# A change to a kernel

A Trainium2 kernel in raw Bass. Each change is traced through the code before it is run; then its result is given, and at the end why.

## The inputs

The reference program's inputs, by name, type and shape:

~~~text
x: float32 [3125, 256]
src: int32 [50000]
dst: int32 [50000]
L0_gnn_Wq: float32 [256, 256]
L0_gnn_Wk: float32 [256, 256]
L0_gnn_Wv: float32 [256, 256]
L0_gnn_O_w: float32 [256, 256]
L0_gnn_O_b: float32 [256]
L0_gnn_ln1_w: float32 [256]
L0_gnn_ln1_b: float32 [256]
L0_gnn_f1_w: float32 [256, 512]
L0_gnn_f1_b: float32 [512]
L0_gnn_f2_w: float32 [512, 256]
L0_gnn_f2_b: float32 [256]
L0_gnn_ln2_w: float32 [256]
L0_gnn_ln2_b: float32 [256]
L0_gnn_gru_w_ih: float32 [256, 768]
L0_gnn_gru_w_hh: float32 [256, 768]
L0_gnn_gru_b_ih: float32 [768]
L0_gnn_gru_b_hh: float32 [768]
L0_ffn_Wg: float32 [8, 256]
L0_ffn_bg: float32 [8]
L0_ffn_W1: float32 [8, 1024, 256]
L0_ffn_b1: float32 [8, 1024]
L0_ffn_W2: float32 [8, 256, 1024]
L0_ffn_b2: float32 [8, 256]
~~~

## The kernel

This version passes the check below. Parts that the changes do not touch are left out, as marked.

~~~python
import concourse.bass as bass
from concourse import mybir
from contextlib import ExitStack
F32 = mybir.dt.float32
I32 = mybir.dt.int32
U32 = mybir.dt.uint32
F32R = mybir.dt.float32r
ALU = mybir.AluOpType
ACT = mybir.ActivationFunctionType
AX = mybir.AxisListType
P = 128
NODES, EDGES, D = 3125, 50000, 256
HEADS = 8
DH = D // HEADS
TILES = -(-NODES // P)
NPAD = TILES * P
KC = D // P
SLOTS = 3
GE = 4
BATCHES = -(-EDGES // (SLOTS * GE * P))
GROUPS = BATCHES * SLOTS
COLS = GROUPS * GE
EPS = 1e-5
TILE_BITS = TILES.bit_length()
TILE_MAX = 1 << TILE_BITS
WINDOW = 2 * P
AT_MORE = SLOTS * TILE_BITS
BATCH_BITS = BATCHES.bit_length()
AHEAD = 2
X_LOADS = 5
PARTS = 2
PRODUCTS = ((0, 1), (1, 0), (0, 0))
# ... lines 33 to 39 stand in the diff
        psum = lambda name, shape: ctx.enter_context(nc.psum_tensor("attn_" + name, shape, F32))
        ident = keep["ident"]
        wqkv = sb("wqkv", [P, KC, 3 * D])
# ... lines 43 to 48 left out
        prob = sb("prob", [P, SLOTS, HEADS, HEADS])
# ... lines 50 to 57 left out
        qkv_ps = psum("qkv_ps", [P, SLOTS, 2, 512])
        x_loaded = [sem(f"x_loaded_{n}") for n in range(X_LOADS)]
        w_loaded, id_loaded = sem("w_loaded"), sem("id_loaded")
        var_ready, std_ready = sem("var_ready"), sem("std_ready")
        norm_ready, xnT_done, xnT_copied = sem("norm_ready"), sem("xnT_done"), sem("xnT_copied")
        qkv_done, qkv_copied = sem("qkv_done"), sem("qkv_copied")
        shifted, exped, prob_ready = sem("shifted"), sem("exped"), sem("prob_ready")
# ... lines 65 to 72 stand in the diff
                step(t, t, t)
            loops = TILES // SLOTS - 2
            with eng.Fori(0, loops) as k:
# ... lines 76 to 80 left out
        def _(sp):
            for n in range(X_LOADS):
                part = slice(n * X_TILES, (n + 1) * X_TILES)
                sp.dma_start(X[:, part, :], x_in[:, part, :]).then_inc(x_loaded[n], 16)
            sp.dma_start(ident[:, :], ins["ident"]).then_inc(id_loaded, 16)
            sp.dma_start(wqkv[:, :, :], w_in).then_inc(w_loaded, 16)
            sp.dma_start(keep["O_b"][:, :], ins["O_b"]).then_inc(bias_loaded, 16)
            def store(t, slot, n):
                sp.wait_ge(x1_ready, t + 1)
# ... lines 90 to 96 stand in the diff
            nc.vector.memset(keep["eps"][:, :], EPS)
            for n in range(X_LOADS):
                dve.wait_ge(x_loaded[n], 16)
                for t in range(n * X_TILES, (n + 1) * X_TILES):
                    nc.vector.bn_stats(stats[:, t, :], X[:, t, :])
# ... lines 102 to 108 left out
            def norm(t, slot, n):
# ... lines 110 to 112 left out
                nc.vector.tensor_scalar(xn[:, slot, :], X[:, bass.ds(t, 1), :].rearrange("p a d -> p (a d)"),
                                        moments[:, bass.ds(t, 1), 0:1].rearrange("p a d -> p (a d)"), rstd[:, bass.ds(t, 1)],
                                        ALU.subtract, ALU.mult).then_inc(norm_ready, 1)
            def step(t, slot, n):
# ... lines 117 to 121 left out
                shape = [P, HEADS, HEADS, DH]
# ... lines 123 to 133 left out
                nc.vector.tensor_tensor(s, s, bcast(greatest[:, :], 2, [P, HEADS, HEADS]), ALU.subtract).then_inc(shifted, 1)
            def normalize(t, slot):
# ... lines 136 to 140 left out
                nc.vector.tensor_tensor(prob[:, slot, :, :], prob[:, slot, :, :], bcast(total[:, :], 2, [P, HEADS, HEADS]),
                                        ALU.mult).then_inc(prob_ready, 1)
            norm(0, 0, 0)
            norm(1, 1, 1)
            over_tiles(dve, step)
            normalize(TILES - 1, (TILES - 1) % SLOTS)
# ... lines 147 to 158 stand in the diff
            def copy_qkv(t, slot, n):
                act.wait_ge(qkv_done, t + 1)
# ... lines 161 to 163 left out
                nc.scalar.activation(qkv[:, slot, 0:D], qkv_ps[:, slot, 0, 0:D], ACT.Copy, scale=float(DH) ** -0.5)
                nc.scalar.activation(qkv[:, slot, D:half], qkv_ps[:, slot, 0, D:half], ACT.Copy)
                nc.scalar.activation(qkv[:, slot, half:], qkv_ps[:, slot, 1, 0:half], ACT.Copy)
                act.drain().then_inc(qkv_copied, 1)
            def keep_x1(t):
                act.wait_ge(x1_summed, t + 1)
                nc.scalar.activation(X1[:, bass.ds(t, 1), :].rearrange("p a d -> p (a d)"), x1_ps[:, 0:D], ACT.Copy).then_inc(x1_ready, 1)
# ... lines 171 to 189 left out
        def _(pe):
            pe.wait_ge(id_loaded, 16)
            pe.wait_ge(w_loaded, 16)
            def transpose_xn(t, slot, n):
                pe.wait_ge(norm_ready, t + 1)
                if n:
                    pe.wait_ge(xnT_copied, t)
                for c in range(KC):
                    mm = nc.tensor.transpose(xnT_ps[:, c * P:(c + 1) * P], xn[:, slot, c * P:(c + 1) * P], ident[:, :])
                mm.then_inc(xnT_done, 1)
            def project(t, slot, n):
                pe.wait_ge(xnT_copied, t + 1)
                if n >= SLOTS:
                    pe.wait_ge(qkv_copied, t - SLOTS + 1)
                for half in range(2):
                    for c in range(KC):
                        mm = nc.tensor.matmul(qkv_ps[:, slot, half, 0:3 * D // 2], xnT[:, slot, c, :],
                                              wqkv[:, c, half * 3 * D // 2:(half + 1) * 3 * D // 2],
                                              start=(c == 0), stop=(c == KC - 1))
                mm.then_inc(qkv_done, 1)
            def sum_values(t, slot, n):
# ... lines 211 to 213 left out
                for g in range(HEADS):
                    mm = nc.tensor.matmul(x1_ps[:, 0:D], ident[:, :], vprod[:, slot, g, :], start=(g == 0), stop=(g == HEADS - 1))
                mm.then_inc(x1_summed, 1)
# ... lines 217 to 230 left out
        def _(pool):
            def keep_xn(t, slot, n):
                pool.wait_ge(norm_ready, t + 1)
                nc.gpsimd.tensor_tensor(tile_of(XN, t), xn[:, slot, :], keep["O_b"][:, :], ALU.add).then_inc(xn_kept, 1)
            pool.wait_ge(bias_loaded, 16)
            keep_xn(0, 0, 0)
            keep_xn(1, 1, 1)
            def step(t, slot, n):
                if n + 2 < TILES:
                    keep_xn(t + 2, (slot + 2) % SLOTS, n + 2)
                pool.wait_ge(prob_ready, t + 1)
                if n >= SLOTS:
                    pool.wait_ge(x1_summed, t - SLOTS + 1)
                shape = [P, HEADS, HEADS, DH]
                v = qkv[:, slot, 2 * D:3 * D].rearrange("p (g d) -> p g d", g=HEADS)
                nc.gpsimd.tensor_tensor(vprod[:, slot, :, :].rearrange("p g (h d) -> p g h d", h=HEADS),
                                        bcast(prob[:, slot, :, :].rearrange("p h g -> p g h"), 3, shape),
                                        bcast(v, 2, shape), ALU.mult).then_inc(vprod_ready, 1)
            over_tiles(pool, step)
# ... lines 250 to 252 left out
def load_kept(eng, names, ins, keep, loaded):
    for name, shape in names.items():
        whole = tuple(slice(None) for _ in shape)
        eng.dma_start(keep[name][whole], ins[name]).then_inc(loaded, 16)
    eng.wait_ge(loaded, 16 * len(names))
def pipeline(eng, count, slots, stages, warmup=0):
    span = max(lag for _, lag in stages)
    start = -(-(span + warmup + slots) // slots) * slots
    loops = (count - 1 - warmup - start) // slots
    def step(i, n):
        for work, lag in stages:
            if 0 <= n - lag < count:
                work(i - lag, (n - lag) % slots, n - lag)
    for i in range(start):
        step(i, i)
    with eng.Fori(0, loops) as k:
        for h in range(slots):
            step(k * slots + start + h, start + h)
    for i in range(start + loops * slots, count + span):
        step(i, i)
def tile_of(array, t):
    return array[:, bass.ds(t, 1), :].rearrange("p a d -> p (a d)")
def graph_phase(nc, X, XN, X1, S, x1_dram, ins, keep):
    FC = 2 * D // P
    with ExitStack() as ctx:
        sb = lambda name, shape, dt=F32: ctx.enter_context(nc.sbuf_tensor("graph_" + name, shape, dt))
        sem = lambda name: ctx.enter_context(nc.semaphore("graph_" + name))
        psum = lambda name, shape: ctx.enter_context(nc.psum_tensor("graph_" + name, shape, F32))
# ... lines 281 to 301 left out
        last = sb("last", [P, TILES])
        index = sb("index", [P, SLOTS, GE], I32)
        rows = sb("rows", [P, SLOTS, GE, D])
# ... lines 305 to 338 left out
        index_made, index_seen = sem("index_made"), sem("index_seen")
# ... lines 340 to 351 left out
        block = ctx.enter_context(nc.Block())
# ... lines 353 to 374 left out
                def part(k):
                    for work, lag in parts[k]:
                        if 0 <= n - lag < TILES:
                            work(i - lag, (n - lag) % SLOTS, n - lag)
# ... lines 379 to 400 left out
        def _(sp):
            sp.dma_start(dst[:, :], ins["dst"]).then_inc(dst_loaded, 16)
            sp.dma_start(src[:, :], ins["src"]).then_inc(src_loaded, 16)
            load_kept(sp, GNN_KEPT, ins, keep, kept_loaded)
        @block.gpsimd
        def _(pool):
            nc.gpsimd.iota(iota_w[:, :], [[1, WINDOW]], base=0, channel_multiplier=0, allow_small_or_imprecise_dtypes=True)
            nc.gpsimd.iota(iota_more[:, :], [[WINDOW, 1 + TILES // 2]], base=0, channel_multiplier=0, allow_small_or_imprecise_dtypes=True)
            pool.drain().then_inc(iota_made, 1)
            pool.wait_ge(ends_made, 1)
            nc.gpsimd.partition_all_reduce(ends_all[:, :, :].rearrange("p a g -> p (a g)"), ends[:, :, :].rearrange("p a g -> p (a g)"),
                                           P, bass.bass_isa.ReduceOp.max).then_inc(ends_reduced, 1)
            pool.wait_ge(src_loaded, 16)
            def gather(g, slot, n):
                if n >= SLOTS:
                    pool.wait_ge(group_summed, g - SLOTS + 1)
                nc.gpsimd.tensor_copy(index[:, slot, :], src[:, bass.ds(g * GE, GE)]).then_inc(index_made, 1)
                pool.wait_ge(index_made, g + 1)
                pool.sem_inc(index_seen, 1)
                for j in range(GE):
                    nc.gpsimd.indirect_dma_start(out=rows[:, slot, j, :], out_offset=None, in_=x1_dram,
                                                 in_offset=bass.IndirectOffsetOnAxis(ap=index[:, slot, j:j + 1].bitcast(U32), axis=0)).then_inc(rows_loaded[slot], 16)
            pipeline(pool, GROUPS, SLOTS, [(gather, 0)])
# ... lines 424 to 583 left out
        def _(act):
            def copy_attnT(t, slot, n):
# ... lines 586 to 588 left out
                nc.scalar.activation(attnT[:, :, :].rearrange("p c n -> p (c n)"), turned_ps[:, 0:D], ACT.Copy).then_inc(attnT_copied, 1)
# ... lines 590 to 592 left out
            def copy_h1T(t, slot, n):
# ... lines 594 to 596 left out
                nc.scalar.activation(h1T[:, slot, :, :].rearrange("p c n -> p (c n)"), turned_ps[:, 0:D], ACT.Copy).then_inc(h1T_copied, 1)
# ... lines 598 to 607 left out
            def copy_h2T(t, slot, n):
# ... lines 609 to 611 left out
                nc.scalar.activation(h2T[:, slot, :, :].rearrange("p c n -> p (c n)"), turned_ps[:, 0:D], ACT.Copy).then_inc(h2T_copied, 1)
# ... lines 613 to 627 left out
        def _(pe):
            def sum_window(slot, done):
# ... lines 630 to 633 left out
                mm.then_inc(done, 1)
# ... lines 635 to 638 left out
            def general(g, slot, b):
                _, more, before = unpack(pe, g)
                first_window(g, slot, b)
                with pe.If(more > 0):
                    with pe.Fori(0, more) as j:
                        pe.wait_ge(more_onehot, before + j + 1)
# ... lines 645 to 658 left out
            def transpose(source, made, done, user):
                def stage(t, slot, n):
                    whole = source[:, slot, :] if len(source.shape) == 3 else source
                    pe.wait_ge(made, t + 1)
                    turned_free(t, n, user)
                    for c in range(KC):
                        mm = nc.tensor.transpose(turned_ps[:, c * P:(c + 1) * P], whole[:, c * P:(c + 1) * P], ident[:, :])
                    mm.then_inc(done, 1)
# ... lines 667 to 672 left out
            def project(t, slot, n):
# ... lines 674 to 678 left out
                for c in range(KC):
                    mm = nc.tensor.matmul(out_ps[:, 0, :], attnT[:, c, :], keep["O_w"][:, c, :], start=(c == 0), stop=(c == KC - 1))
                mm.then_inc(attn_out_done, 1)
            def by_feature(ps, weights, chunks, first, hT, slot):
                for k in range(chunks):
                    for c in range(KC):
                        mm = nc.tensor.matmul(ps[:, k, :], weights[:, c, first + k * P:first + (k + 1) * P], hT[:, slot, c, :],
# ... lines 686 to 692 left out
            def down(t, slot, n):
# ... lines 694 to 698 left out
                for k in range(FC):
                    mm = nc.tensor.matmul(out_ps[:, 1, :], fT[:, slot, k, :], keep["f2_w"][:, k, :], start=(k == 0), stop=(k == FC - 1))
                mm.then_inc(f_out_done, 1)
# ... lines 702 to 714 left out
EXPERTS, HIDDEN, TOP = 8, 1024, 2
HC = HIDDEN // P
# ... lines 717 to 723 stand in the diff
    def __init__(self, nc, ctx, w1_in, w2_in):
        sb = lambda name, shape: ctx.enter_context(nc.sbuf_tensor(name, shape, F32))
# ... lines 726 to 751 stand in the diff
        psum = lambda name, shape: ctx.enter_context(nc.psum_tensor("route_" + name, shape, F32))
        ident, wg, bg = keep["ident"], keep["wg"], keep["bg"]
# ... lines 754 to 760 left out
        cand = sb("cand", [P, TILES, EXPERTS])
        chosen = sb("chosen", [P, TOP, TILES, EXPERTS])
        either = sb("either", [P, TILES, EXPERTS])
        best = sb("best", [P, TOP, TILES])
        top = sb("top", [P, TILES])
        ratio = sb("ratio", [P, TILES])
        scan = sb("scan", [P, 2, TILES, EXPERTS])
# ... lines 768 to 774 stand in the diff
        number = sb("number", [P, EXPERTS])
# ... lines 776 to 799 stand in the diff
                nc.vector.bn_stats(stats[:, t, :], X[:, t, :])
            dve.drain()
# ... lines 802 to 807 left out
            def norm(t, slot, n):
                if n >= SLOTS:
                    dve.wait_ge(xnT_copied, t - SLOTS + 1)
                nc.vector.tensor_scalar(xn[:, slot, :], tile_of(X, t), moments[:, bass.ds(t, 1), 0:1].rearrange("p a d -> p (a d)"),
                                        rstd[:, bass.ds(t, 1)], ALU.subtract, ALU.mult).then_inc(norm_made, 1)
# ... lines 813 to 837 left out
            nc.vector.tensor_tensor(ratio[:, :], best[:, 1, :], best[:, 0, :], ALU.subtract).then_inc(margin_made, 1)
# ... lines 839 to 869 left out
            nc.vector.tensor_copy(groups[:, EXPERTS:2 * EXPERTS], starts[:, now, :])
            nc.vector.tensor_scalar(starts[:, now, :], starts[:, now, :], float(SROWS), None, ALU.mult)
            dve.drain()
            nc.vector.tensor_tensor(rank[:, :, :], rank[:, :, :], bcast(starts[:, now, :], 1, full), ALU.add)
            dve.drain()
            for c in range(TOP):
                nc.vector.tensor_tensor(cand[:, :, :], rank[:, :, :], chosen[:, c, :, :], ALU.mult)
# ... lines 877 to 901 stand in the diff
            nc.scalar.activation(std[:, :], moments[:, :, 1:2].rearrange("p t a -> p (t a)"), ACT.Sqrt, bias=keep["eps"][:, 0:1]).then_inc(std_made, 1)
            def copy(t, slot, n):
                act.wait_ge(xnT_done, t + 1)
                if n >= SLOTS:
                    act.wait_ge(gate_done, t - SLOTS + 1)
                nc.scalar.activation(tile_of(XN, t), xn[:, slot, :], ACT.Copy)
                nc.scalar.activation(xnT[:, slot, :, :].rearrange("p c n -> p (c n)"), xnT_ps[:, 0:D], ACT.Copy).then_inc(xnT_copied, 1)
# ... lines 909 to 914 stand in the diff
                pe.wait_ge(norm_made, t + 1)
                if n:
                    pe.wait_ge(xnT_copied, t)
                for c in range(KC):
                    mm = nc.tensor.transpose(xnT_ps[:, c * P:(c + 1) * P], xn[:, slot, c * P:(c + 1) * P], ident[:, :])
                mm.then_inc(xnT_done, 1)
            def score(t, slot, n):
                pe.wait_ge(xnT_copied, t + 1)
                for c in range(KC):
                    mm = nc.tensor.matmul(gate_ps[:, bass.ds(t * EXPERTS, EXPERTS)], xnT[:, slot, c, :], wg[:, c, :], start=(c == 0), stop=(c == KC - 1))
                mm.then_inc(gate_done, 1)
            pe.wait_ge(kept_loaded, 16 * len(MOE_KEPT))
            pipeline(pe, TILES, SLOTS, [(transpose, 0), (score, 1)])
            pe.wait_ge(either_made, 1)
# ... lines 929 to 959 stand in the diff
        psum = lambda name, shape: ctx.enter_context(nc.psum_tensor("moe_" + name, shape, F32))
        ident, b1, b2 = keep["ident"], keep["b1"], keep["b2"]
        w1, w2 = weights.w1, weights.w2
        x = sb("x", [P, SG, D])
        xT = sb("xT", [P, PARTS, KC, SROWS])
        hT_whole = sb("hT_whole", [P, HC, SROWS])
        hT = sb("hT", [P, PARTS, HC, SROWS])
        y = sb("y", [P, SG, D])
        HB = 4
        h_ps = psum("h_ps", [P, HB, 512])
        xT_ps = psum("xT_ps", [P, KC, SROWS])
        y_ps = psum("y_ps", [P, SG, D])
# ... lines 972 to 978 stand in the diff
            count = eng.value_load(groups[0:1, bass.ds(e, 1)], min_val=1, max_val=MAX_SG)
# ... lines 980 to 1029 stand in the diff
                with pe.Fori(0, count) as j:
                    q = before + j
                    pe.wait_ge(xT_copied, q + 1)
                    for k in range(HC):
                        if k >= HB:
                            pe.wait_ge(h_made, q * HC + k - HB + 1)
                        for c in range(KC):
                            for a, b in PRODUCTS:
                                mm = nc.tensor.matmul(h_ps[:, k % HB, 0:SROWS], w1[:, slot, a, c, k * P:(k + 1) * P].bitcast(F32R), xT[:, b, c, :].bitcast(F32R),
                                                      start=(c == 0 and (a, b) == PRODUCTS[0]), stop=(c == KC - 1 and (a, b) == PRODUCTS[-1]))
                        mm.then_inc(h_done, 1)
                    transpose(q + 1)
                    for i in range(SG):
                        for k in range(HC):
                            if i == 0:
                                pe.wait_ge(h_split, q * HC + k + 1)
                            for a, b in PRODUCTS:
                                mm = nc.tensor.matmul(y_ps[:, i, :], hT[:, a, k, i * P:(i + 1) * P].bitcast(F32R), w2[:, slot, b, k, :].bitcast(F32R),
# ... lines 1048 to 1053 stand in the diff
        def _(act):
# ... lines 1055 to 1061 stand in the diff
                    for k in range(HC):
                        act.wait_ge(h_done, q * HC + k + 1)
                        nc.scalar.activation(hT_whole[:, k, :], h_ps[:, k % HB, 0:SROWS], ACT.Relu, bias=b1[:, bass.ds(e * HC + k, 1)]).then_inc(h_made, 1)
                    copy_xT(q + 1)
                    act.wait_ge(h_split, q * HC + HC)
            copy_xT(0)
            over_experts(act, expert)
        @block.vector
        def _(dve):
# ... lines 1071 to 1077 stand in the diff
                    for k in range(HC):
                        dve.wait_ge(h_made, q * HC + k + 1)
                        nc.vector.tensor_copy(hT[:, 0, k, :].bitcast(F32R), hT_whole[:, k, :])
                        dve.drain()
# ... lines 1082 to 1148 stand in the diff
        for name, shape in MOE_KEPT.items():
# ... lines 1150 to 1158 stand in the diff
           L0_ffn_W2, L0_ffn_b2):
    import numpy as np
    import concourse.bacc as bacc
    from concourse.bass_utils import run_bass_kernel_spmd as run
    def by_tile(a):
        return np.asarray(a).reshape(-1, P, a.shape[-1]).transpose(1, 0, 2)
# ... lines 1165 to 1186 left out
    ins = {name[3:]: nc.dram_tensor(name, a.shape, mybir.dt.from_np(a.dtype), kind="ExternalInput").ap() for name, a in arrays.items()}
    out = nc.dram_tensor("out", [NPAD, D], F32, kind="ExternalOutput").ap()
    build_program(nc, ins, out)
    result = run(nc, [arrays], core_ids=[0])
    return result.results[0]["out"][:NODES]
~~~

## The check

Each version is built for the chip and then run in the instruction-level simulator with its race detector on. The run must end, and the outputs must be finite and agree with the reference within bounds. A version can fail by a data race, a semaphore race, a deadlock, NaN or inf, wrong values, a read of memory that it has not written, or a refusal by the build. The simulator fills memory that was never written with NaN and refuses most reads of bytes that still belong to an earlier tile.

## Change 1, to the kernel above

~~~diff
--- before.py
+++ after.py
@@ -33,7 +33,7 @@
 X_TILES = TILES // X_LOADS
 def bcast(ap, axis, shape):
     return ap.unsqueeze(axis).broadcast_to(shape)
-def attention_phase(nc, X, XN, X1, S, x_in, w_in, x1_dram, xs_dram, ys_dram, ins, keep):
+def attention_phase(nc, X, XN, X1, S, x_in, w_in, x1_dram, y_dram, ins, keep):
     with ExitStack() as ctx:
         sb = lambda name, shape, dt=F32: ctx.enter_context(nc.sbuf_tensor("attn_" + name, shape, dt))
         sem = lambda name: ctx.enter_context(nc.semaphore("attn_" + name))
@@ -65,8 +65,7 @@
         vprod_ready, x1_ready, x1_stored = sem("vprod_ready"), sem("x1_ready"), sem("x1_stored")
         x1_summed = sem("x1_summed")
         bias_loaded, xn_kept = sem("bias_loaded"), sem("xn_kept")
-        s_cleared, slots_cleared = sem("s_cleared"), sem("slots_cleared")
-        fills = sum(-(-dram.shape[0] // P // TILES) for dram in (xs_dram, ys_dram))
+        s_cleared, padding_cleared = sem("s_cleared"), sem("padding_cleared")
         block = ctx.enter_context(nc.Block())
         def over_tiles(eng, step):
             for t in range(SLOTS):
@@ -90,7 +89,7 @@
                 sp.dma_start(x1_dram[bass.ds(t * P, P), :], X1[:, bass.ds(t, 1), :].rearrange("p a d -> p (a d)")).then_inc(x1_stored, 16)
             over_tiles(sp, store)
             sp.wait_ge(x1_stored, 16 * TILES)
-            sp.wait_ge(slots_cleared, 16 * fills)
+            sp.wait_ge(padding_cleared, 16 * TOP)
         @block.vector
         def _(dve):
             nc.vector.memset(S[:, :, :], 0.0).then_inc(s_cleared, 1)
@@ -147,12 +146,8 @@
         @block.scalar
         def _(act):
             act.wait_ge(s_cleared, 1)
-            for dram in (xs_dram, ys_dram):
-                per = dram.shape[0] // P
-                rows = dram.rearrange("(p r) d -> p r d", p=P)
-                for r in range(0, per, TILES):
-                    m = min(TILES, per - r)
-                    act.dma_start(rows[:, r:r + m, :], S[:, 0:m, :]).then_inc(slots_cleared, 16)
+            for c in range(TOP):
+                act.dma_start(y_dram[c * NPAD + NODES:(c + 1) * NPAD, :], S[0:NPAD - NODES, 0, :]).then_inc(padding_cleared, 16)
             def copy_xnT(t, slot, n):
                 act.wait_ge(xnT_done, t + 1)
                 nc.scalar.activation(xnT[:, slot, :, :].rearrange("p c n -> p (c n)"), xnT_ps[:, 0:D], ACT.Copy).then_inc(xnT_copied, 1)
@@ -717,7 +712,7 @@
 SG = 2
 SROWS = SG * P
 MAX_SG = (TOP * NODES + EXPERTS * SROWS) // SROWS
-SLOT_ROWS = MAX_SG * SROWS
+SLOT_TILES = MAX_SG * SG
 FAR = -3e38
 MOE_KEPT = dict(wg=[P, KC, EXPERTS], bg=[P, EXPERTS], b1=[P, EXPERTS * HC], b2=[P, EXPERTS, D])
 class Weights:
@@ -726,26 +721,22 @@
         self.nc, self.w1_in, self.w2_in = nc, w1_in, w2_in
         self.w1_whole, self.w2_whole = sb("w1_whole", [P, KC, HIDDEN]), sb("w2_whole", [P, HC, D])
         self.w1, self.w2 = sb("w1", [P, 2, PARTS, KC, HIDDEN]), sb("w2", [P, 2, PARTS, HC, D])
-        self.loaded, self.high_made, self.split_made, self.seen = [
-            ctx.enter_context(nc.semaphore(f"weights_{name}")) for name in ("loaded", "high_made", "split_made", "seen")]
-    def load(self, pool, e):
-        pool.dma_start(self.w1_whole[:, :, :], self.w1_in[bass.ds(e, 1), :, :, :].rearrange("a p c h -> p (a c) h")).then_inc(self.loaded, 16)
-        pool.dma_start(self.w2_whole[:, :, :], self.w2_in[bass.ds(e, 1), :, :, :].rearrange("a p c h -> p (a c) h")).then_inc(self.loaded, 16)
-    def split(self, pool, e, slot):
-        nc = self.nc
-        pool.wait_ge(self.loaded, e * 32 + 32)
-        pool.sem_inc(self.seen, 1)
+        self.loaded, self.high_made, self.split_made = [
+            ctx.enter_context(nc.semaphore(f"weights_{name}")) for name in ("loaded", "high_made", "split_made")]
+    def load(self, sp, e):
+        sp.dma_start(self.w1_whole[:, :, :], self.w1_in[bass.ds(e, 1), :, :, :].rearrange("a p c h -> p (a c) h")).then_inc(self.loaded, 16)
+        sp.dma_start(self.w2_whole[:, :, :], self.w2_in[bass.ds(e, 1), :, :, :].rearrange("a p c h -> p (a c) h")).then_inc(self.loaded, 16)
+    def make_high(self, act, e, slot):
+        act.wait_ge(self.loaded, e * 32 + 32)
         for whole, parts in ((self.w1_whole, self.w1), (self.w2_whole, self.w2)):
-            nc.gpsimd.tensor_copy(parts[:, slot, 0, :, :].bitcast(F32R), whole[:, :, :])
-        pool.drain().then_inc(self.high_made, 1)
-        pool.wait_ge(self.high_made, e + 1)
-        pool.sem_inc(self.seen, 1)
+            self.nc.scalar.activation(parts[:, slot, 0, :, :].bitcast(F32R), whole[:, :, :], ACT.Copy)
+        act.drain().then_inc(self.high_made, 1)
+    def make_rest(self, dve, e, slot):
+        dve.wait_ge(self.high_made, e + 1)
         for whole, parts in ((self.w1_whole, self.w1), (self.w2_whole, self.w2)):
-            nc.gpsimd.tensor_tensor(parts[:, slot, 1, :, :].bitcast(F32R), whole[:, :, :], parts[:, slot, 0, :, :], ALU.subtract)
-        pool.drain().then_inc(self.split_made, 1)
-        pool.wait_ge(self.split_made, e + 1)
-        pool.sem_inc(self.seen, 1)
-def route_phase(nc, X, XN, xs_dram, prob, place, groups, weights, ins, keep):
+            self.nc.vector.tensor_tensor(parts[:, slot, 1, :, :].bitcast(F32R), whole[:, :, :], parts[:, slot, 0, :, :], ALU.subtract)
+        dve.drain().then_inc(self.split_made, 1)
+def route_phase(nc, X, XN, xn_dram, prob, take, put, groups, weights, ins, keep):
     with ExitStack() as ctx:
         sb = lambda name, shape, dt=F32: ctx.enter_context(nc.sbuf_tensor("route_" + name, shape, dt))
         sem = lambda name: ctx.enter_context(nc.semaphore("route_" + name))
@@ -768,7 +759,17 @@
         rank = sb("rank", [P, TILES, EXPERTS])
         node = sb("node", [P, TILES])
         valid = sb("valid", [P, TILES])
-        spare = sb("spare", [P, TOP])
+        spare = sb("spare", [P, 1])
+        column = sb("column", [P, P])
+        place_i = sb("place_i", [P, TOP, TILES], I32)
+        slot_tile = sb("slot_tile", [P, TOP, TILES])
+        slot_row = sb("slot_row", [P, TOP, TILES])
+        token = sb("token", [P, TOP, TILES])
+        row_onehot = sb("row_onehot", [P, TOP, TILES, P])
+        token_at = sb("token_at", [P, TOP, TILES, SLOT_TILES])
+        used = sb("used", [P, SLOT_TILES])
+        from_row = sb("from_row", [P, SLOT_TILES])
+        to_row = sb("to_row", [P, SLOT_TILES])
         order = sb("order", [P, EXPERTS])
         below = sb("below", [P, P])
         ones = sb("ones", [P, P])
@@ -776,24 +777,30 @@
         number_i = sb("number_i", [P, EXPERTS], I32)
         starts = sb("starts", [P, 2, EXPERTS])
         place_f = sb("place_f", [P, TOP, TILES])
-        scatter_to = sb("scatter_to", [P, TILES, TOP], I32)
-        index = sb("index", [P, SLOTS, TOP], I32)
-        row = sb("row", [P, SLOTS, D])
         xnT_ps = psum("xnT_ps", [P, 512])
         gate_ps = psum("gate_ps", [P, 512])
         prefix_ps = psum("prefix_ps", [P, 512])
         count_ps = psum("count_ps", [P, 512])
+        slots_ps = psum("slots_ps", [P, 512])
         var_made, std_made, norm_made = sem("var_made"), sem("std_made"), sem("norm_made")
         xnT_done, xnT_copied, gate_done = sem("xnT_done"), sem("xnT_copied"), sem("gate_done")
         iotas_made, either_made, counted = sem("iotas_made"), sem("either_made"), sem("counted")
-        margin_made, ratio_made, place_made = sem("margin_made"), sem("ratio_made"), sem("place_made")
-        index_made, index_seen, row_made = sem("index_made"), sem("index_seen"), sem("row_made")
-        scattered = [sem(f"scattered_{s}") for s in range(SLOTS)]
+        margin_made, ratio_made = sem("margin_made"), sem("ratio_made")
+        onehots_made, slots_done, xn_stored = sem("onehots_made"), sem("slots_done"), sem("xn_stored")
         kept_loaded = sem("kept_loaded")
         block = ctx.enter_context(nc.Block())
         @block.sync
         def _(sp):
             load_kept(sp, MOE_KEPT, ins, keep, kept_loaded)
+            weights.load(sp, 0)
+            rows = xn_dram.rearrange("(t p) d -> p t d", p=P)
+            for n in range(X_LOADS):
+                part = slice(n * X_TILES, (n + 1) * X_TILES)
+                sp.wait_ge(xnT_copied, (n + 1) * X_TILES)
+                sp.dma_start(rows[:, part, :], XN[:, part, :]).then_inc(xn_stored, 16)
+            sp.wait_ge(weights.split_made, 1)
+            weights.load(sp, 1)
+            sp.wait_ge(xn_stored, 16 * X_LOADS)
         @block.vector
         def _(dve):
             for t in range(TILES):
@@ -877,25 +884,42 @@
                 dve.drain()
                 nc.vector.tensor_reduce(place_f[:, c, :], cand[:, :, :], AX.X, ALU.add)
                 dve.drain()
-            nc.vector.tensor_copy(place[:, :, :], place_f[:, :, :].rearrange("p c t -> p t c"))
-            nc.vector.tensor_scalar(valid[:, :], valid[:, :], -1.0, 1.0, ALU.mult, ALU.add)
-            dve.drain()
+            nc.vector.tensor_copy(place_i[:, :, :], place_f[:, :, :])
+            dve.drain()
+            nc.vector.tensor_scalar(place_i[:, :, :], place_i[:, :, :], P.bit_length() - 1, None, ALU.arith_shift_right)
+            dve.drain()
+            nc.vector.tensor_copy(slot_tile[:, :, :], place_i[:, :, :])
             for c in range(TOP):
-                nc.vector.scalar_tensor_tensor(place_f[:, c, :], valid[:, :], spare[:, c:c + 1], place_f[:, c, :], ALU.mult, ALU.add)
-            dve.drain()
-            nc.vector.tensor_copy(scatter_to[:, :, :], place_f[:, :, :].rearrange("p c t -> p t c"))
+                nc.vector.scalar_tensor_tensor(token[:, c, :], node[:, :], float(c * NPAD + 1), valid[:, :], ALU.add, ALU.mult)
+            dve.drain()
+            nc.vector.scalar_tensor_tensor(slot_row[:, :, :], slot_tile[:, :, :], -float(P), place_f[:, :, :], ALU.mult, ALU.add)
+            dve.drain()
+            for c in range(TOP):
+                nc.vector.tensor_tensor(row_onehot[:, c, :, :], bcast(column[:, :], 1, [P, TILES, P]), bcast(slot_row[:, c, :], 2, [P, TILES, P]), ALU.is_equal)
+                shape = [P, TILES, SLOT_TILES]
+                nc.vector.tensor_tensor(token_at[:, c, :, :], bcast(column[:, 0:SLOT_TILES], 1, shape), bcast(slot_tile[:, c, :], 2, shape), ALU.is_equal)
+                dve.drain()
+                nc.vector.tensor_tensor(token_at[:, c, :, :], token_at[:, c, :, :], bcast(token[:, c, :], 2, shape), ALU.mult)
+                dve.drain().then_inc(onehots_made, 1)
             dve.wait_ge(ratio_made, 1)
             nc.vector.tensor_scalar(top[:, :], ratio[:, :], 1.0, None, ALU.add)
-            dve.drain().then_inc(place_made, 1)
+            dve.drain()
             nc.vector.reciprocal(top[:, :], top[:, :])
             dve.drain()
             nc.vector.tensor_copy(prob[:, :, 0], top[:, :])
             nc.vector.tensor_tensor(prob[:, :, 1], top[:, :], ratio[:, :], ALU.mult)
-            def copy_row(t, slot, n):
-                if n >= SLOTS:
-                    dve.wait_ge(scattered[slot], 2 * 16 * (n // SLOTS) if isinstance(t, int) else (t - slot) // SLOTS * (2 * 16))
-                nc.vector.tensor_copy(row[:, slot, :], tile_of(XN, t)).then_inc(row_made, 1)
-            pipeline(dve, TILES, SLOTS, [(copy_row, 0)])
+            dve.wait_ge(slots_done, 1)
+            nc.vector.tensor_scalar(used[:, :], slots_ps[:, 0:SLOT_TILES], 0.0, None, ALU.is_gt)
+            nc.vector.tensor_scalar(to_row[:, :], slots_ps[:, 0:SLOT_TILES], -1.0, spare[:, 0:1], ALU.add, ALU.subtract)
+            nc.vector.tensor_scalar(from_row[:, :], slots_ps[:, 0:SLOT_TILES], float(NPAD), -float(NPAD), ALU.is_gt, ALU.mult)
+            nc.vector.memset(take[:, SLOT_TILES:], 0)
+            dve.drain()
+            nc.vector.tensor_tensor(from_row[:, :], from_row[:, :], slots_ps[:, 0:SLOT_TILES], ALU.add)
+            nc.vector.tensor_tensor(to_row[:, :], to_row[:, :], used[:, :], ALU.mult)
+            dve.drain()
+            nc.vector.tensor_scalar(take[:, 0:SLOT_TILES], from_row[:, :], -1.0, 0.0, ALU.add, ALU.max)
+            nc.vector.tensor_scalar(put[:, :], to_row[:, :], spare[:, 0:1], None, ALU.add)
+            weights.make_rest(dve, 0, 0)
         @block.scalar
         def _(act):
             act.wait_ge(var_made, 1)
@@ -909,6 +933,7 @@
             pipeline(act, TILES, SLOTS, [(copy, 0)])
             act.wait_ge(margin_made, 1)
             nc.scalar.activation(ratio[:, :], ratio[:, :], ACT.Exp).then_inc(ratio_made, 1)
+            weights.make_high(act, 0, 0)
         @block.tensor
         def _(pe):
             def transpose(t, slot, n):
@@ -929,31 +954,21 @@
             flat = either[:, :, :].rearrange("p t e -> p (t e)")
             nc.tensor.matmul(prefix_ps[:, 0:TILES * EXPERTS], below[:, :], flat, start=True, stop=True)
             nc.tensor.matmul(count_ps[:, 0:TILES * EXPERTS], ones[:, :], flat, start=True, stop=True).then_inc(counted, 1)
+            for c in range(TOP):
+                pe.wait_ge(onehots_made, c + 1)
+                for t in range(TILES):
+                    mm = nc.tensor.matmul(slots_ps[:, 0:SLOT_TILES], row_onehot[:, c, t, :], token_at[:, c, t, :],
+                                          start=(c == 0 and t == 0), stop=(c == TOP - 1 and t == TILES - 1))
+            mm.then_inc(slots_done, 1)
         @block.gpsimd
         def _(pool):
             f = dict(allow_small_or_imprecise_dtypes=True)
             nc.gpsimd.iota(node[:, :], [[P, TILES]], base=0, channel_multiplier=1, **f)
-            nc.gpsimd.iota(spare[:, :], [[P, TOP]], base=SLOT_ROWS, channel_multiplier=1, **f)
+            nc.gpsimd.iota(spare[:, :], [[1, 1]], base=TOP * NPAD, channel_multiplier=1, **f)
             nc.gpsimd.iota(order[:, :], [[-1, EXPERTS]], base=EXPERTS, channel_multiplier=0, **f)
+            nc.gpsimd.iota(column[:, :], [[1, P]], base=0, channel_multiplier=0, **f)
             nc.gpsimd.iota(below[:, :], [[1, P]], base=0, channel_multiplier=-1, **f).then_inc(iotas_made, 1)
-            weights.load(pool, 0)
-            weights.split(pool, 0, 0)
-            weights.load(pool, 1)
-            pool.wait_ge(place_made, 1)
-            def scatter(t, slot, n):
-                if n >= SLOTS:
-                    pool.wait_ge(scattered[slot], 2 * 16 * (n // SLOTS) if isinstance(t, int) else (t - slot) // SLOTS * (2 * 16))
-                nc.gpsimd.tensor_copy(index[:, slot, :], scatter_to[:, bass.ds(t, 1), :].rearrange("p a c -> p (a c)")).then_inc(index_made, 1)
-                pool.wait_ge(index_made, t + 1)
-                pool.wait_ge(row_made, t + 1)
-                pool.sem_inc(index_seen, 1)
-                for c in range(TOP):
-                    nc.gpsimd.indirect_dma_start(out=xs_dram, out_offset=bass.IndirectOffsetOnAxis(ap=index[:, slot, c:c + 1].bitcast(U32), axis=0),
-                                                 in_=row[:, slot, :], in_offset=None).then_inc(scattered[slot], 16)
-            pipeline(pool, TILES, SLOTS, [(scatter, 0)])
-            for s in range(SLOTS):
-                pool.wait_ge(scattered[s], 2 * 16 * len(range(s, TILES, SLOTS)))
-def expert_phase(nc, xs_dram, ys_dram, weights, groups, keep):
+def expert_phase(nc, xn_dram, y_dram, weights, take, put, groups, keep):
     with ExitStack() as ctx:
         sb = lambda name, shape, dt=F32: ctx.enter_context(nc.sbuf_tensor("moe_" + name, shape, dt))
         sem = lambda name: ctx.enter_context(nc.semaphore("moe_" + name))
@@ -972,7 +987,9 @@
         h_split, xT_high = sem("h_split"), sem("xT_high")
         x_loaded, xT_done, xT_copied = sem("x_loaded"), sem("xT_done"), sem("xT_copied")
         h_done, h_made, y_done, y_made, y_stored = sem("h_done"), sem("h_made"), sem("y_done"), sem("y_made"), sem("y_stored")
-        expert_done, weights_free = sem("expert_done"), sem("weights_free")
+        expert_done, take_made, put_made, y_free = sem("expert_done"), sem("take_made"), sem("put_made"), sem("y_free")
+        take_index = sb("take_index", [P, SG], I32)
+        put_index = sb("put_index", [P, SG], I32)
         weights_seen, ends_seen = sem("weights_seen"), sem("ends_seen")
         block = ctx.enter_context(nc.Block())
         def span(eng, e):
@@ -980,50 +997,54 @@
             before = eng.value_load(groups[0:1, bass.ds(e + EXPERTS, 1)], min_val=0, max_val=MAX_SG - 1)
             return count, before
         def over_experts(eng, body):
-            with eng.Fori(0, EXPERTS // 2) as k:
-                body(2 * k, 0)
-                body(2 * k + 1, 1)
+            with eng.Fori(0, EXPERTS // 2 - 1) as k:
+                body(2 * k, 0, True)
+                body(2 * k + 1, 1, True)
+            body(EXPERTS - 2, 0, True)
+            body(EXPERTS - 1, 1, False)
+        @block.sync
+        def _(sp):
+            with sp.Fori(2, EXPERTS) as e:
+                sp.wait_ge(weights.split_made, e)
+                weights.load(sp, e)
         @block.gpsimd
         def _(pool):
-            weights.split(pool, 1, 1)
-            weights.load(pool, 2)
-            def turn(e, slot):
-                pool.wait_ge(expert_done, e - 1)
-                pool.sem_inc(weights_free, 1)
-                weights.split(pool, e, slot)
-            with pool.Fori(1, EXPERTS // 2 - 1) as k:
-                for slot in range(2):
-                    turn(2 * k + slot, slot)
-                    weights.load(pool, 2 * k + slot + 1)
-            turn(EXPERTS - 2, 0)
-            weights.load(pool, EXPERTS - 1)
-            turn(EXPERTS - 1, 1)
-        @block.sync
-        def _(sp):
-            rows = lambda dram, q: dram[bass.ds(q * SROWS, SROWS), :].rearrange("(i p) d -> p i d", p=P)
-            last = EXPERTS - 1
-            count, before = span(sp, last)
-            sp.sem_inc(y_stored, 1)
-            sp.dma_start(x[:, :, :], rows(xs_dram, 0)).then_inc(x_loaded, 16)
-            with sp.Fori(0, before + count) as i:
+            def fetch(q):
+                nc.gpsimd.tensor_copy(take_index[:, :], take[:, bass.ds(q * SG, SG)]).then_inc(take_made, 1)
+                pool.wait_ge(take_made, q + 1)
+                pool.sem_inc(ends_seen, 1)
+                for i in range(SG):
+                    nc.gpsimd.indirect_dma_start(out=x[:, i, :], out_offset=None, in_=xn_dram,
+                                                 in_offset=bass.IndirectOffsetOnAxis(ap=take_index[:, i:i + 1].bitcast(U32), axis=0)).then_inc(x_loaded, 16)
+            def give(q):
+                nc.gpsimd.tensor_copy(put_index[:, :], put[:, bass.ds(q * SG, SG)]).then_inc(put_made, 1)
+                pool.wait_ge(put_made, q + 1)
+                pool.sem_inc(ends_seen, 1)
+                for i in range(SG):
+                    nc.gpsimd.indirect_dma_start(out=y_dram, out_offset=bass.IndirectOffsetOnAxis(ap=put_index[:, i:i + 1].bitcast(U32), axis=0),
+                                                 in_=y[:, i, :], in_offset=None).then_inc(y_stored, 16)
+            pool.sem_inc(y_free, 1)
+            count, before = span(pool, EXPERTS - 1)
+            fetch(0)
+            with pool.Fori(0, before + count) as i:
                 q = nc.s_assert_within(i, 0, MAX_SG - 1, skip_runtime_bounds_check_because="no routing fills more groups")
-                sp.wait_ge(xT_done, q + 1)
-                sp.dma_start(x[:, :, :], rows(xs_dram, q + 1)).then_inc(x_loaded, 16)
-                sp.wait_ge(y_made, q + 1)
-                sp.dma_start(rows(ys_dram, q), y[:, :, :]).then_inc(y_stored, 16)
-            sp.wait_ge(y_stored, (before + count) * 16 + 1)
-            sp.sem_inc(ends_seen, 1)
-            sp.wait_ge(x_loaded, (before + count) * 16 + 16)
-            sp.sem_inc(ends_seen, 1)
+                pool.wait_ge(xT_done, q + 1)
+                fetch(q + 1)
+                pool.wait_ge(y_made, q + 1)
+                give(q)
+                pool.wait_ge(y_stored, q * (16 * SG) + 16 * SG)
+                pool.sem_inc(y_free, 1)
+            pool.wait_ge(x_loaded, (before + count) * (16 * SG) + 16 * SG)
+            pool.sem_inc(ends_seen, 1)
         @block.tensor
         def _(pe):
             def transpose(q):
-                pe.wait_ge(x_loaded, q * 16 + 16)
+                pe.wait_ge(x_loaded, q * (16 * SG) + 16 * SG)
                 for c in range(KC):
                     for i in range(SG):
                         mm = nc.tensor.transpose(xT_ps[:, c, i * P:(i + 1) * P], x[:, i, c * P:(c + 1) * P], ident[:, :])
                 mm.then_inc(xT_done, 1)
-            def expert(e, slot):
+            def expert(e, slot, more):
                 count, before = span(pe, e)
                 pe.wait_ge(weights.split_made, e + 1)
                 pe.sem_inc(weights_seen, 1)
@@ -1048,6 +1069,7 @@
                                                       start=(k == 0 and (a, b) == PRODUCTS[0]), stop=(k == HC - 1 and (a, b) == PRODUCTS[-1]))
                     mm.then_inc(y_done, 1)
                 pe.drain().then_inc(expert_done, 1)
+            pe.sem_inc(expert_done, 1)
             transpose(0)
             over_experts(pe, expert)
         @block.scalar
@@ -1055,7 +1077,11 @@
             def copy_xT(q):
                 act.wait_ge(xT_done, q + 1)
                 nc.scalar.activation(xT[:, 0, :, :].bitcast(F32R), xT_ps[:, :, :], ACT.Copy).then_inc(xT_high, 1)
-            def expert(e, slot):
+            def expert(e, slot, more):
+                if more:
+                    act.wait_ge(expert_done, e + 1)
+                    act.sem_inc(weights_seen, 1)
+                    weights.make_high(act, e + 1, 1 - slot)
                 count, before = span(act, e)
                 with act.Fori(0, count) as j:
                     q = before + j
@@ -1071,7 +1097,9 @@
             def split_xT(q):
                 dve.wait_ge(xT_high, q + 1)
                 nc.vector.tensor_tensor(xT[:, 1, :, :].bitcast(F32R), xT_ps[:, :, :], xT[:, 0, :, :], ALU.subtract).then_inc(xT_copied, 1)
-            def expert(e, slot):
+            def expert(e, slot, more):
+                if more:
+                    weights.make_rest(dve, e + 1, 1 - slot)
                 count, before = span(dve, e)
                 with dve.Fori(0, count) as j:
                     q = before + j
@@ -1082,67 +1110,60 @@
                         nc.vector.tensor_tensor(hT[:, 1, k, :].bitcast(F32R), hT_whole[:, k, :], hT[:, 0, k, :], ALU.subtract).then_inc(h_split, 1)
                     split_xT(q + 1)
                     dve.wait_ge(y_done, q + 1)
-                    dve.wait_ge(y_stored, q * 16 + 1)
+                    dve.wait_ge(y_free, q + 1)
                     nc.vector.tensor_tensor(y[:, :, :], y_ps[:, :, :],
                                             b2[:, bass.ds(e, 1), :].broadcast_to([P, SG, D]), ALU.add).then_inc(y_made, 1)
             split_xT(0)
             over_experts(dve, expert)
-def combine_phase(nc, X, ys_dram, prob, place, out):
+def combine_phase(nc, X, y_dram, prob, out):
     with ExitStack() as ctx:
         sb = lambda name, shape, dt=F32: ctx.enter_context(nc.sbuf_tensor("sum_" + name, shape, dt))
         sem = lambda name: ctx.enter_context(nc.semaphore("sum_" + name))
-        index = sb("index", [P, SLOTS, TOP], I32)
-        y = sb("y", [P, SLOTS, TOP, D])
-        result = sb("result", [P, SLOTS, D])
-        index_made, index_seen = sem("index_made"), sem("index_seen")
-        y_loaded = [sem(f"y_loaded_{s}") for s in range(SLOTS)]
-        result_made, stored = sem("result_made"), [sem(f"stored_{s}") for s in range(SLOTS)]
+        y = sb("y", [P, TOP, TILES, D])
+        y_loaded = [sem(f"y_loaded_{n}") for n in range(X_LOADS)]
+        result_made, stored = sem("result_made"), sem("stored")
         block = ctx.enter_context(nc.Block())
-        @block.gpsimd
-        def _(pool):
-            def gather(t, slot, n):
-                if n >= SLOTS:
-                    pool.wait_ge(result_made, t - SLOTS + 1)
-                nc.gpsimd.tensor_copy(index[:, slot, :], place[:, bass.ds(t, 1), :].rearrange("p a c -> p (a c)")).then_inc(index_made, 1)
-                pool.wait_ge(index_made, t + 1)
-                pool.sem_inc(index_seen, 1)
-                for c in range(TOP):
-                    nc.gpsimd.indirect_dma_start(out=y[:, slot, c, :], out_offset=None, in_=ys_dram,
-                                                 in_offset=bass.IndirectOffsetOnAxis(ap=index[:, slot, c:c + 1].bitcast(U32), axis=0)).then_inc(y_loaded[slot], 16)
-            pipeline(pool, TILES, SLOTS, [(gather, 0)])
+        part = lambda n: slice(n * X_TILES, (n + 1) * X_TILES)
+        def load(eng, c):
+            rows = y_dram[c * NPAD:(c + 1) * NPAD, :].rearrange("(t p) d -> p t d", p=P)
+            for n in range(X_LOADS):
+                eng.dma_start(y[:, c, part(n), :], rows[:, part(n), :]).then_inc(y_loaded[n], 16)
+        @block.sync
+        def _(sp):
+            load(sp, 0)
+            rows = out.rearrange("(t p) d -> p t d", p=P)
+            for n in range(X_LOADS):
+                sp.wait_ge(result_made, n + 1)
+                sp.dma_start(rows[:, part(n), :], X[:, part(n), :]).then_inc(stored, 16)
+            sp.wait_ge(stored, 16 * X_LOADS)
+        @block.scalar
+        def _(act):
+            load(act, 1)
         @block.vector
         def _(dve):
-            def add(t, slot, n):
-                dve.wait_ge(y_loaded[slot], 2 * 16 * (n // SLOTS + 1) if isinstance(t, int) else (t - slot) // SLOTS * 32 + 32)
-                if n >= SLOTS:
-                    dve.wait_ge(stored[slot], 16 * (n // SLOTS) if isinstance(t, int) else (t - slot) // SLOTS * 16)
-                nc.vector.scalar_tensor_tensor(result[:, slot, :], y[:, slot, 0, :], prob[:, bass.ds(t, 1), 0:1].rearrange("p a c -> p (a c)"), tile_of(X, t), ALU.mult, ALU.add)
-                dve.drain()
-                nc.vector.scalar_tensor_tensor(result[:, slot, :], y[:, slot, 1, :], prob[:, bass.ds(t, 1), 1:2].rearrange("p a c -> p (a c)"), result[:, slot, :], ALU.mult, ALU.add).then_inc(result_made, 1)
-            pipeline(dve, TILES, SLOTS, [(add, 0)])
-        @block.sync
-        def _(sp):
-            def store(t, slot, n):
-                sp.wait_ge(result_made, t + 1)
-                sp.dma_start(out[bass.ds(t * P, P), :], result[:, slot, :]).then_inc(stored[slot], 16)
-            pipeline(sp, TILES, SLOTS, [(store, 0)])
-            for s in range(SLOTS):
-                sp.wait_ge(stored[s], 16 * len(range(s, TILES, SLOTS)))
+            for n in range(X_LOADS):
+                dve.wait_ge(y_loaded[n], 16 * TOP)
+                for c in range(TOP):
+                    for t in range(n * X_TILES, (n + 1) * X_TILES):
+                        nc.vector.scalar_tensor_tensor(X[:, t, :], y[:, c, t, :], prob[:, t, c:c + 1], X[:, t, :], ALU.mult, ALU.add)
+                    dve.drain()
+                dve.drain().then_inc(result_made, 1)
 def build_program(nc, ins, out):
     x1_dram = nc.dram_tensor("x1_rows", [NPAD, D], F32).ap()
-    xs_dram = nc.dram_tensor("slot_inputs", [SLOT_ROWS + TOP * P, D], F32).ap()
-    ys_dram = nc.dram_tensor("slot_outputs", [SLOT_ROWS, D], F32).ap()
+    xn_dram = nc.dram_tensor("xn_rows", [NPAD, D], F32).ap()
+    y_dram = nc.dram_tensor("y_rows", [TOP * NPAD + P, D], F32).ap()
     with ExitStack() as ctx:
         sb = lambda name, shape, dt=F32: ctx.enter_context(nc.sbuf_tensor(name, shape, dt))
         X, XN = sb("X", [P, TILES, D]), sb("XN", [P, TILES, D])
         prob = sb("prob", [P, TILES, TOP])
-        place = sb("place", [P, TILES, TOP], I32)
+        take = sb("take", [P, SLOT_TILES + SG], I32)
+        put = sb("put", [P, SLOT_TILES], I32)
         groups = sb("groups", [P, 2 * EXPERTS], I32)
         keep = dict(ident=sb("ident", [P, P]), eps=sb("eps", [P, 1]), O_b=sb("O_b", [P, D]))
         with ExitStack() as gnn:
             X1 = gnn.enter_context(nc.sbuf_tensor("X1", [P, TILES, D], F32))
             S = gnn.enter_context(nc.sbuf_tensor("S", [P, TILES + 1, D], F32))
-            attention_phase(nc, X, XN, X1, S, ins["x"], ins["w_qkv"], x1_dram, xs_dram, ys_dram, ins, keep)
+            attention_phase(nc, X, XN, X1, S, ins["x"], ins["w_qkv"], x1_dram, y_dram, ins, keep)
             for name, shape in GNN_KEPT.items():
                 keep[name] = gnn.enter_context(nc.sbuf_tensor(name, shape, F32))
             graph_phase(nc, X, XN, X1, S, x1_dram, ins, keep)
@@ -1150,9 +1171,9 @@
             keep[name] = sb(name, shape)
         with ExitStack() as moe:
             weights = Weights(nc, moe, ins["w1"], ins["w2"])
-            route_phase(nc, X, XN, xs_dram, prob, place, groups, weights, ins, keep)
-            expert_phase(nc, xs_dram, ys_dram, weights, groups, keep)
-        combine_phase(nc, X, ys_dram, prob, place, out)
+            route_phase(nc, X, XN, xn_dram, prob, take, put, groups, weights, ins, keep)
+            expert_phase(nc, xn_dram, y_dram, weights, take, put, groups, keep)
+        combine_phase(nc, X, y_dram, prob, out)
 def kernel(x, src, dst, L0_gnn_Wq, L0_gnn_Wk, L0_gnn_Wv, L0_gnn_O_w, L0_gnn_O_b, L0_gnn_ln1_w, L0_gnn_ln1_b,
            L0_gnn_f1_w, L0_gnn_f1_b, L0_gnn_f2_w, L0_gnn_f2_b, L0_gnn_ln2_w, L0_gnn_ln2_b, L0_gnn_gru_w_ih,
            L0_gnn_gru_w_hh, L0_gnn_gru_b_ih, L0_gnn_gru_b_hh, L0_ffn_Wg, L0_ffn_bg, L0_ffn_W1, L0_ffn_b1,
~~~

### Trace

1. The hunks in order.
 - Attention: `xs_dram`/`ys_dram` become `y_dram`. ACT clears two padding ranges from `S`, counted on `padding_cleared`.
 - Constants: `SLOT_TILES = MAX_SG * SG`.
 - `Weights`: loads go to SP, high parts to ACT, rests to DVE. `seen` goes.
 - Route buffers: `spare` becomes [P,1]. New are `column`, `place_i`, `slot_tile`, `slot_row`, `token`, `row_onehot`, `token_at`, `used`, `from_row`, `to_row` and the PSUM bank `slots_ps`.
 - Route engines: SP stores XN to `xn_dram`. DVE builds one-hots and later `take` and `put`. PE adds 50 matmuls. The Pool scatter goes.
 - Expert: Pool gathers x and scatters y by index, with `y_free`, `take_made` and `put_made`. ACT and DVE prepare the next weights. `expert_done` gets a seed increment.
 - Combine: plain loads, in-place sum in X. `build_program`: new DRAM tensors and index arrays.

2. Sizes. NPAD = 25*128 = 3200. MAX_SG = (6250+2048)//256 = 32, so SLOT_TILES = 64. `take` is [P,66], `put` is [P,64], and `y_dram` has 6400+128 = 6528 rows.

3. Padding. Each DMA writes 75 rows: 3125..3199 and 6325..6399. The source is `S[0:75, 0, :]`, read after `s_cleared`. SP waits 16*2 before the block ends, so S is free for the next phase.

4. SBUF in route. Outer arrays, kept arrays and weights: X and XN 51200, weights 16384+65536, `b2` 8192, the rest about 2.7 KB, near 144,000 bytes. New route arrays: 25600 + 12800 + about 2 KB. Visible older ones add about 15 KB. The sum is near 200,000 against about 212,800, more than 5 KiB below. PSUM has five banks. Combine's y is 51200 bytes after the weights are gone.

5. XN store. Does SP read `XN` tiles 0..4 too early? It waits `xnT_copied` >= 5. ACT's XN copy stands before the activation that increments, and ScalarE's queue is strict FIFO. The last wait is 25, the total.

6. Slot arithmetic. `place_i` is shifted by P.bit_length()-1 = 7, after a drain. For place 300: tile 2, row -256+300 = 44. `token` is (node + c*3200+1)*valid: 1..3125 or 3201..6325, and 0 for padding nodes. A drain stands before each dependent read. `column` is written before the last iota, which carries `iotas_made`. DVE's own wait on it is in left-out lines.

7. The matmul. lhsT is [128 nodes, 128 rows] and rhs is [128, 64], with one start at c=0,t=0 and one stop at c=1,t=24. Its bank is `slots_ps` alone, so no other group clears its bits. PE waits `onehots_made` 1, then 2, each on a drain. DVE reads after `slots_done`, with at most one PSUM tensor per instruction.

8. Values. Token 3201: `from_row` = -3200+3201 = 1, and take = 0. `to_row` = 3200, so put = 3200. An unused slot gives take = max(-1,0) = 0 and put = spare = 6400+p. Columns 64 and 65 of `take` are memset to 0, so `fetch(32)` reads written bytes. All indices lie in range.

9. Weights. Route: `loaded` reaches 32, ACT makes the high part, DVE makes the rest, `split_made` = 1, and then SP loads expert 1. Expert e=0: ACT needs `expert_done` >= 1, given by the seed, and `loaded` >= 64. Middle, e=3: ACT waits for 4, meaning expert 2 has drained, and writes slot 0, which expert 2 used. SP's load 4 needs `split_made` >= 4, reached in expert 2's body. Last, e=7: `more` is False, so no wait for a load 8. PE finishing expert e-1 needs nothing from ACT's or DVE's expert e body, since each has already ended its group loop for e-1. No cycle appears. `w1_whole` is overwritten only after DVE's drain, itself after ACT's.

10. Fetch. `fetch(q+1)` overwrites `take_index` and x after `xT_done` >= q+1. That follows PE's wait `x_loaded` >= 32q+32, so both DMAs have landed and the transposes have read x. `x_loaded` cannot be filled by a later fetch. The last trip fetches q = total, and Pool waits for it.

11. Give. `pool.wait_ge(y_made, q + 1)`, a copy to `put_index`, a wait on `put_made`, then two scatters. Pool waits `y_stored` >= 32q+32 before `y_free`, so y and `put_index` are safe between groups. DVE waits `y_free` >= q+1: 1 at the start, 2 after group 0.

12. Are the two scatters of one give disjoint? Used rows are unique, each being one (c, node). Unused slots are different. `spare` is now one column, `[[1, 1]], base=TOP * NPAD, channel_multiplier=1`, so every unused slot on partition p names row 6400+p, in either tile of the group. Suppose an expert's last group holds 40 rows. Tile i=0 has partitions 40..127 unused and tile i=1 has all 128. DMA i=0 writes rows 6440..6527, and DMA i=1 writes 6400..6527. Both write 6440..6527.

13. Does a line order them? The loop issues i=0 and then i=1 with no wait between; the wait on `y_stored` comes after both. The Trainium skill's DMA page says that two DMAs through the same engine or queue are not ordered in their writes, and that only a completion semaphore orders them. Nothing closes this. The replaced scatter had `[[P, TOP]]`, a separate spare range for each of its two concurrent DMAs, which the new code drops. The overlap needs some expert whose count modulo 256 lies in 1..127, or an expert with none. With eight experts and 6250 assignments that is nearly certain.

14. Does it harm values? Combine reads rows 0..6399 only, so the spare rows are never read. The fault is a write-write race on DRAM and not a wrong result. The bytes written are finite.

15. Combine. `y_loaded[n]` gets 16 from SP and 16 from ACT, and DVE waits for 32, the full sum. Rows 0..6399 are all written, by put or by the clear. X is updated for c=0, drained, updated for c=1, and drained with `result_made`. SP stores after that.

16. Weighing. Slot arithmetic, weight rotation, semaphore totals and space hold. What remains open is step 13: two indirect scatters in flight write the same spare rows of `y_dram`. If the detector resolves indirect rows and does not order one queue's DMAs, it reports this in the first partly filled group. If it skips such rows, the version passes. The forecast is a data race, with real doubt.

Verdict before the run: it fails with a data race (chance of passing: 46 in 100).

### Result

The version failed with a data race.

~~~text
RaceCondition: Single-core race (core 0)
WRITE(y_rows) without proper synchronization with prior op WRITE(y_rows) that updates moe_y_stored to 336, but this WRITE only waited on moe_y_stored >= 320. Both are SDMA packets (numbered per (queue, engine) ring, over the whole run, in the order their producers registered them): prior is packet #440 on SWDGE queue 0 (qPoolDynamic) engine 0; current is packet #441 on SWDGE queue 0 (qPoolDynamic) engine 0: same ring (engine 0), but no packet from #440 up to (not including) #441 carries DMB or WB, and a bit on the later packet itself orders nothing before it. Remedy: DMB or WB on the earlier p [cut]
Prior Instruction I-26032 :  PL DMACopy out=[dt.float32@y_rows_set:[[256, 6528], [1, 256]]] in=[dt.float32@moe_y_set:[[512, 128], [1, 256]], dt.uint32@moe_put_index_set:[[2, 128], [1, 1]], R[Pool_last_index_26030]] queue=qPoolDynamic mode=Copy oob_is_err=True cce_op=AluOpType.bypass single_packet=False ant_dge_precooked=False  update:S[moe_y_stored]+=16
Current Instruction I-26035 :  PL DMACopy out=[dt.float32@y_rows_set:[[256, 6528], [1, 256]]] in=[dt.float32@moe_y_set+256:[[512, 128], [1, 256]], dt.uint32@moe_put_index_set+1:[[2, 128], [1, 1]], R[Pool_last_index_26033]] queue=qPoolDynamic mode=Copy oob_is_err=True cce_op=AluOpType.bypass single_packet=False ant_dge_precooked=False  update:S[moe_y_stored]+=16
~~~

## Why change 1 failed

Another version passed the same check. Against the failing version:

~~~diff
--- before.py
+++ after.py
@@ -759,7 +759,7 @@
         rank = sb("rank", [P, TILES, EXPERTS])
         node = sb("node", [P, TILES])
         valid = sb("valid", [P, TILES])
-        spare = sb("spare", [P, 1])
+        spare = sb("spare", [P, SLOT_TILES])
         column = sb("column", [P, P])
         place_i = sb("place_i", [P, TOP, TILES], I32)
         slot_tile = sb("slot_tile", [P, TOP, TILES])
@@ -910,7 +910,7 @@
             nc.vector.tensor_tensor(prob[:, :, 1], top[:, :], ratio[:, :], ALU.mult)
             dve.wait_ge(slots_done, 1)
             nc.vector.tensor_scalar(used[:, :], slots_ps[:, 0:SLOT_TILES], 0.0, None, ALU.is_gt)
-            nc.vector.tensor_scalar(to_row[:, :], slots_ps[:, 0:SLOT_TILES], -1.0, spare[:, 0:1], ALU.add, ALU.subtract)
+            nc.vector.scalar_tensor_tensor(to_row[:, :], slots_ps[:, 0:SLOT_TILES], -1.0, spare[:, :], ALU.add, ALU.subtract)
             nc.vector.tensor_scalar(from_row[:, :], slots_ps[:, 0:SLOT_TILES], float(NPAD), -float(NPAD), ALU.is_gt, ALU.mult)
             nc.vector.memset(take[:, SLOT_TILES:], 0)
             dve.drain()
@@ -918,7 +918,7 @@
             nc.vector.tensor_tensor(to_row[:, :], to_row[:, :], used[:, :], ALU.mult)
             dve.drain()
             nc.vector.tensor_scalar(take[:, 0:SLOT_TILES], from_row[:, :], -1.0, 0.0, ALU.add, ALU.max)
-            nc.vector.tensor_scalar(put[:, :], to_row[:, :], spare[:, 0:1], None, ALU.add)
+            nc.vector.tensor_tensor(put[:, :], to_row[:, :], spare[:, :], ALU.add)
             weights.make_rest(dve, 0, 0)
         @block.scalar
         def _(act):
@@ -964,7 +964,7 @@
         def _(pool):
             f = dict(allow_small_or_imprecise_dtypes=True)
             nc.gpsimd.iota(node[:, :], [[P, TILES]], base=0, channel_multiplier=1, **f)
-            nc.gpsimd.iota(spare[:, :], [[1, 1]], base=TOP * NPAD, channel_multiplier=1, **f)
+            nc.gpsimd.iota(spare[:, :], [[0, MAX_SG], [P, SG]], base=TOP * NPAD, channel_multiplier=1, **f)
             nc.gpsimd.iota(order[:, :], [[-1, EXPERTS]], base=EXPERTS, channel_multiplier=0, **f)
             nc.gpsimd.iota(column[:, :], [[1, P]], base=0, channel_multiplier=0, **f)
             nc.gpsimd.iota(below[:, :], [[1, P]], base=0, channel_multiplier=-1, **f).then_inc(iotas_made, 1)
@@ -1151,7 +1151,7 @@
 def build_program(nc, ins, out):
     x1_dram = nc.dram_tensor("x1_rows", [NPAD, D], F32).ap()
     xn_dram = nc.dram_tensor("xn_rows", [NPAD, D], F32).ap()
-    y_dram = nc.dram_tensor("y_rows", [TOP * NPAD + P, D], F32).ap()
+    y_dram = nc.dram_tensor("y_rows", [TOP * NPAD + SG * P, D], F32).ap()
     with ExitStack() as ctx:
         sb = lambda name, shape, dt=F32: ctx.enter_context(nc.sbuf_tensor(name, shape, dt))
         X, XN = sb("X", [P, TILES, D]), sb("XN", [P, TILES, D])
~~~

The pair is the two scatters of one `give(q)`: prior `in=...moe_y_set`, current `moe_y_set+256`. An update to 336 is the 21st increment of 16, so this is q = 10, i = 0. The current write is i = 1, and Pool had waited only for 320 = 10*32. The wait on `y_stored` stands after both.

`nc.gpsimd.iota(spare[:, :], [[1, 1]], base=TOP * NPAD, channel_multiplier=1` gives each unused slot of partition p row 6400+p, whichever half i it is in. Where both halves of a group have an unused slot on p, both DMAs write that row. The deciding rule, in the message and the DMA page alike, is that two writes on one ring are unordered without a barrier or a completion wait.

The repair's `[[0, MAX_SG], [P, SG]]` makes the spare row 6400+p+128*i. The [P, SLOT_TILES] `spare`, both `spare[:, :]` operands and `TOP * NPAD + SG * P` (6656 rows) carry it. This is a cure: the two DMAs no longer share a row. The old kernel's scatter was protected likewise by `spare` with `[[P, TOP]]`.

On a chip (not run) the outputs would likely survive: combine reads rows 0..6399 only, and the contested rows start at 6400.

The trace in hindsight. The forecast was right. Steps 12 and 13 decided it: a shared spare row, and no wait between i=0 and i=1. The result settles step 16's doubt whether the detector resolves the rows and leaves two writes on one ring unordered.

Step 8 is false in "`to_row` = 3200": at partition p it is 3200-(6400+p) = -3200-p, and only `put` comes back to 3200. Step 16 is false in "in the first partly filled group": a last group of 128 to 255 rows has a full i=0 half and no overlap, and the report came at q = 10. Step 4's "about 15 KB" for older arrays and step 6's wait on `iotas_made` rested on left-out lines. Step 14's harmless spare rows agree with the code.

To carry over. When unused slots of an indirect scatter are sent to dump rows, check that every DMA in flight at once has its own range, even if nobody reads those rows; the same ring does not order the writes.
